# A change to a kernel

A Trainium2 kernel in raw Bass. Each change is traced through the code before it is run; then its result is given, and at the end why.

## The inputs

From the reference program:

~~~python
kernel_name = 'mk_vit_tower_cls_d2_tok_img768_r4_7e6ee8'
~~~

The reference program's inputs, by name, type and shape:

~~~text
x: float32 [64, 3, 224, 224]
cls_tok: float32 [1, 1, 192]
L0_tok_W: float32 [192, 768]
L0_tok_b: float32 [192]
L0_tok_class_token: float32 [1, 192]
L0_tok_gamma: float32 [192]
L0_tok_beta: float32 [192]
L0_attn_in_proj_w: float32 [384, 192]
L0_attn_conv_w: float32 [192, 1, 4]
L0_attn_conv_b: float32 [192]
L0_attn_dt_w: float32 [192, 192]
L0_attn_dt_b: float32 [192]
L0_attn_B_w: float32 [16, 192]
L0_attn_C_w: float32 [16, 192]
L0_attn_A_log: float32 [192, 16]
L0_attn_D_param: float32 [192]
L0_attn_out_w: float32 [192, 192]
L0_attn_ln_g: float32 [192]
L0_attn_ln_b: float32 [192]
L0_ffn_Wg: float32 [192, 4]
L0_ffn_bg: float32 [4]
L0_ffn_W1: float32 [4, 192, 768]
L0_ffn_b1: float32 [4, 768]
L0_ffn_W2: float32 [4, 768, 192]
L0_ffn_b2: float32 [4, 192]
L1_attn_W_in: float32 [192, 768]
L1_attn_W_x: float32 [384, 80]
L1_attn_W_dt: float32 [48, 384]
L1_attn_b_dt: float32 [384]
L1_attn_A_log: float32 [384, 16]
L1_attn_D_skip: float32 [384]
L1_attn_W_out: float32 [384, 192]
L1_attn_gamma: float32 [192]
L1_attn_beta: float32 [192]
L1_ffn_Wg: float32 [192, 8]
L1_ffn_W1: float32 [8, 192, 768]
L1_ffn_b1: float32 [8, 768]
L1_ffn_W2: float32 [8, 768, 192]
L1_ffn_b2: float32 [8, 192]
~~~

## The kernel

This version passes the check below. Parts that the changes do not touch are left out, as marked.

~~~python
from contextlib import ExitStack
import numpy as np
import concourse.bass as bass
from concourse import mybir
F32 = mybir.dt.float32
BF16 = mybir.dt.bfloat16
I32 = mybir.dt.int32
U32 = mybir.dt.uint32
ALU = mybir.AluOpType
ACT = mybir.ActivationFunctionType
AX = mybir.AxisListType
IMAGES = 64
# ... lines 13 to 20 left out
D = 192
F = D // 2
N_STATE = 16
HID = 768
EPS = 1e-5
BANK = 512
# ... lines 27 to 36 left out
class Signal:
    def __init__(self, nc, held, name, per=1, unit=1, primed=True):
        self.sem = held.take(nc, name)
        self.per, self.unit, self.ahead = per, unit, int(primed)
    def now(self, i, k=None):
        return (i + self.ahead) * (self.per * self.unit) + (self.per if k is None else k) * self.unit
    def before(self, i, k=None):
        return (i - 1 + self.ahead) * (self.per * self.unit) + (self.per if k is None else k) * self.unit
def prime(eng, *signals):
    for s in signals:
        eng.sem_inc(s.sem, s.per * s.unit)
class Norm:
    def __init__(self, nc, held, name):
        self.mean = Signal(nc, held, name + "_mean")
        self.centred = Signal(nc, held, name + "_centred")
        self.square = Signal(nc, held, name + "_square")
        self.var = Signal(nc, held, name + "_var")
        self.log = Signal(nc, held, name + "_log")
        self.rstd = Signal(nc, held, name + "_rstd")
# ... lines 56 to 58 left out
    return 16 * len(loads)
def mamba(nc, held, layer, dram, logits, slots, pairs):
    first = layer == 0
# ... lines 62 to 67 stand in the diff
            return ctx.enter_context(nc.sbuf_tensor(f"m{T}_{name}", shape, dt))
        def ps(name, shape):
            return ctx.enter_context(nc.psum_tensor(f"m{T}_ps_{name}", shape, F32))
        def signal(name, per=1, unit=1):
            return Signal(nc, held, f"m{T}_{name}", per, unit)
# ... lines 73 to 90 left out
        if first:
# ... lines 92 to 100 left out
            dt_w = const("dt_w", "dt_w0", [F, 2, D])
            bc_w = const("bc_w", "bc_w0", [F, 2, 32])
            gate_b = const("gate_b", "gate_b0", [ROWS, E])
        else:
            x_w = const("x_w", "x_w1", [P, C, 80])
            dt_w = const("dt_w", "dt_w1", [48, P * C])
# ... lines 107 to 120 left out
        xn = sb("xn", [F, 2, 2, COLS])
        cen = sb("cen", [F, 2, COLS])
        sq = sb("sq", [F, 2, COLS])
        logv = sb("logv", [F, COLS])
        rstd = sb("rstd", [F, COLS])
        u = sb("u", [P, 2, C, COLS])
        sz = sb("sz", [P, 2, C, COLS])
        sp_abs = sb("sp_abs", [P, C, COLS])
        sp_exp = sb("sp_exp", [P, C, COLS])
        sp_one = sb("sp_one", [P, C, COLS])
        sp_raw = sb("sp_raw", [P, C, COLS])
        dt = sb("dt", [P, 2, C, COLS])
        du = sb("du", [P, 2, C, COLS])
        bc_stack = sb("bc_stack", [96, 2, COLS], BF16)
        bc_rest = sb("bc_rest", [32, COLS])
        bc_mid = sb("bc_mid", [32, COLS], BF16)
# ... lines 137 to 140 left out
        state_c = sb("state_c", [P, RING, C, COLS])
# ... lines 142 to 149 left out
        h_keep = sb("h_keep", [F, 2, COLS])
# ... lines 151 to 156 left out
        ps_f = ps("f", [128, 2, BANK])
# ... lines 158 to 162 left out
        norms = {k: Norm(nc, held, f"m{T}_{k}") for k in (["tok"] if first else []) + ["pre", "post", "ffn"]}
        setup = held.take(nc, f"m{T}_setup")
        if first:
# ... lines 166 to 170 left out
            x_proj = signal("x_proj")
            pad_done = signal("pad_done")
            z_proj = signal("z_proj")
            z_copied = signal("z_copied")
# ... lines 175 to 184 left out
        xn_done = signal("xn_done")
        h_kept = signal("h_kept")
        u_done = signal("u_done", 2 if first else 1)
        z_done = signal("z_done")
        dt_proj = signal("dt_proj", C)
        bc_proj = signal("bc_proj")
        raw_done = signal("raw_done", C)
        abs_done = signal("abs_done")
        exp_done = signal("exp_done")
        one_done = signal("one_done")
        log_done = signal("log_done")
        corr_done = signal("corr_done")
        sum_done = signal("sum_done")
        dt_done = signal("dt_done")
        du_done = signal("du_done")
        bc_hi = signal("bc_hi")
        bc_r1 = signal("bc_r1")
        bc_m = signal("bc_m", 2)
        bc_lo = signal("bc_lo")
        b_spread = signal("b_spread", N_STATE)
        c_spread = signal("c_spread", N_STATE)
        c_copied = signal("c_copied", N_STATE)
        decayed = signal("decayed", N_STATE * C)
# ... lines 208 to 214 stand in the diff
        r_done = signal("r_done", 2)
        r_scaled = signal("r_scaled")
        affine = signal("affine", 2)
        h_out_done = signal("h_out_done")
        xf_done = signal("xf_done")
        n_turn = 2 if first else 4
        turn_slot = 12 if first else 11
# ... lines 222 to 227 left out
        half = range(2)
        def ring(n):
            return n % RING if n < N_STATE - 1 else 1
        def ring_free(sig, i, n):
# ... lines 232 to 246 stand in the diff
            load_all(sp, loads, loaded)
            prime(sp, *in_landed)
            def fetch(i, par):
                if first:
# ... lines 251 to 265 left out
        def _(pe):
# ... lines 267 to 272 left out
            else:
                prime(pe, turned, rank_proj, xz_proj)
            def average(src, bank, sig):
                for c in half:
                    mm = nc.tensor.matmul(bank[0:F, 0:COLS], avg[:, :], src[:, c, :], start=(c == 0), stop=(c == 1))
                mm.then_inc(sig.sem, 1)
            def project(bank, m0, m1, weights, src, k):
                for c in range(k):
# ... lines 281 to 296 stand in the diff
                pe.wait_ge(raw_done.sem, raw_done.before(i))
                for c in half:
                    for j in range(4):
                        mm = nc.tensor.transpose(ps_f[0:F, c, j * ROWS:(j + 1) * ROWS],
                                                 gathered[:, j, c * F:(c + 1) * F], ident[0:ROWS, 0:ROWS])
                mm.then_inc(turned.sem, 1)
            def pre_mean(i, par):
                pe.wait_ge(h_done.sem, h_done.now(i))
                average(h[:, par, :, :], ps_f[:, 0, :], norms["pre"].mean)
            def front_var(i, name):
                n = norms[name]
                pe.wait_ge(n.square.sem, n.square.now(i))
                average(sq, ps_f[:, 1, :], n.var)
            def project_both(i, par, sig):
                for c in half:
                    m = (c if sig is x_proj else C + c) * P
                    mm = project(ps_f[:, c, :], m, m + P, in_w, xn[:, par, :, :], 2)
                mm.then_inc(sig.sem, 1)
            def project_xz(i, par, q):
# ... lines 316 to 369 stand in the diff
                                pe.wait_ge(bc_hi.sem, bc_hi.now(i))
                                pe.wait_ge(bc_r1.sem, bc_r1.now(i))
                            if c == 2:
# ... lines 373 to 385 stand in the diff
                    pe.wait_ge(bc_lo.sem, bc_lo.now(i))
                    pe.wait_ge(bc_m.sem, bc_m.now(i))
                pe.wait_ge(driven.sem, driven.now(i, n) if n else driven.before(i))
                nc.tensor.matmul(ps_b[0:P, 0:COLS], select[:, n, 0:P], bc_stack[:, par, :],
                                 start=True, stop=True).then_inc(b_spread.sem, 1)
                pe.wait_ge(c_copied.sem, c_copied.now(i, n) if n else c_copied.before(i))
                nc.tensor.matmul(ps_c[0:P, 0:COLS], select[:, N_STATE + n, 0:P], bc_stack[:, par, :],
                                 start=True, stop=True).then_inc(c_spread.sem, 1)
                if n >= 2:
# ... lines 395 to 401 stand in the diff
                        pe.wait_ge(y_done.sem, y_done.now(i))
                        pe.wait_ge(gate_done.sem, gate_done.before(i))
                    else:
                        pe.wait_ge(r_done.sem, r_done.now(i, 1))
                    project(ps_k, c * F, (c + 1) * F, out_w, y, C).then_inc(out_proj.sem, 1)
                if n == 5:
                    pe.wait_ge(r_done.sem, r_done.now(i))
                    average(r, ps_k, norms["post"].mean)
                if n == 9:
                    pe.wait_ge(h_out_done.sem, h_out_done.now(i))
                    average(h_out, ps_k, norms["ffn"].mean)
                if n in (6, 10):
                    nm = norms["post" if n == 6 else "ffn"]
                    pe.wait_ge(nm.square.sem, nm.square.now(i))
                    average(sq2, ps_k, nm.var)
                t = n - turn_slot
                if 0 <= t < n_turn:
                    src = xf if t >= n_turn - 2 else h_out
                    if t == 0:
                        pe.wait_ge(norms["ffn"].log.sem, norms["ffn"].log.now(i))
# ... lines 422 to 431 left out
                if t == n_turn:
                    pe.wait_ge(rows_done.sem, rows_done.now(i))
                    for j in range(4):
                        for c in half:
# ... lines 436 to 457 stand in the diff
            act.wait_ge(ready, 1)
            prime(act, u_done, z_done, raw_done, abs_done, exp_done, log_done, bc_hi, bc_m, c_copied, decayed, affine,
                  rows_done, stored, *(n.square for n in norms.values()), *(n.log for n in norms.values()),
                  *(n.rstd for n in norms.values()))
            if first:
                prime(act, h_done, pad_done, z_copied)
# ... lines 464 to 469 left out
            def square(i, n, cen, sq):
                act.wait_ge(n.centred.sem, n.centred.now(i))
                nc.scalar.activation(sq[:], cen[:], ACT.Square).then_inc(n.square.sem, 1)
            def inverse_std(i, n, logv, rstd, bank):
                act.wait_ge(n.var.sem, n.var.now(i))
                nc.scalar.activation(logv[:, :], bank[0:F, 0:COLS], ACT.Ln, bias=eps[0:F, :]).then_inc(n.log.sem, 1)
                act.wait_ge(n.log.sem, n.log.now(i))
                nc.scalar.activation(rstd[:, :], logv[:, :], ACT.Exp, scale=-0.5).then_inc(n.rstd.sem, 1)
            def raw_dt(i, c):
# ... lines 479 to 481 left out
                nc.scalar.activation(sp_raw[:, c, :], ps_f[0:P, c % 2, 0:COLS], ACT.Identity,
                                     bias=dt_bias[:, c:c + 1]).then_inc(raw_done.sem, 1)
            def split_hi(i, par, bank):
                act.wait_ge(bc_proj.sem, bc_proj.now(i))
                nc.scalar.activation(bc_stack[0:32, par, :], ps_f[0:32, bank, 0:COLS], ACT.Copy).then_inc(bc_hi.sem, 1)
            def soft_exp(i):
                act.wait_ge(raw_done.sem, raw_done.now(i))
                nc.scalar.activation(sp_abs[:], sp_raw[:], ACT.Abs).then_inc(abs_done.sem, 1)
                act.wait_ge(abs_done.sem, abs_done.now(i))
                act.wait_ge(sum_done.sem, sum_done.before(i))
                nc.scalar.activation(sp_exp[:], sp_abs[:], ACT.Exp, scale=-1.0).then_inc(exp_done.sem, 1)
            def soft_log(i, par):
                act.preload_act_table_set("natural_log")
                act.wait_ge(one_done.sem, one_done.now(i))
                act.wait_ge(exp_done.sem, exp_done.now(i))
                nc.scalar.activation(sp_abs[:], sp_one[:], ACT.Ln).then_inc(log_done.sem, 1)
                act.preload_act_table_set("natural_log_exp_and_others")
# ... lines 499 to 532 stand in the diff
                            act.wait_ge(conv_done.sem, conv_done.now(i, 4 * c + 4))
# ... lines 534 to 572 stand in the diff
                    act.wait_ge(dt_done.sem, dt_done.now(i))
                act.wait_ge(scanned.sem, ring_free(scanned, i, n))
                for c in range(C):
                    nc.scalar.activation(
                        decay[:, ring(n), c, :].rearrange("p (m t) -> p m t", m=2)[:, :, 1:SEQ],
                        dt[:, par, c, :].rearrange("p (m t) -> p m t", m=2)[:, :, 1:SEQ],
                        ACT.Exp, scale=a_neg[:, c, n:n + 1]).then_inc(decayed.sem, 1)
# ... lines 580 to 586 stand in the diff
                    inverse_std(i, norms["post"], logv2, rstd2, ps_k)
                if n == 7:
                    act.wait_ge(r_scaled.sem, r_scaled.now(i))
                    for c in half:
                        nc.scalar.activation(normed[:, c, :], r[:, c, :], ACT.Identity, bias=ln_b[:, c:c + 1],
                                             scale=ln_g[:, c:c + 1]).then_inc(affine.sem, 1)
                if n == 9:
                    square(i, norms["ffn"], cen2, sq2)
                if n == 10:
                    inverse_std(i, norms["ffn"], logv2, rstd2, ps_k)
                t = n - turn_slot
                if 0 <= t < n_turn:
                    act.wait_ge(rows_turned.sem, rows_turned.now(i, t + 1))
                    if t == 0:
                        act.wait_ge(stored.sem, stored.before(i))
                    dst = rows if t >= n_turn - 2 else rows_h
                    nc.scalar.activation(dst[:, 2 * (t % 2):2 * (t % 2) + 2, :].rearrange("p a b -> p (a b)"),
                                         ps_k[0:ROWS, 0:2 * D], ACT.Copy).then_inc(rows_done.sem, 1)
                if n == 15:
                    if first:
                        act.wait_ge(h_out_done.sem, h_out_done.now(i))
                        act.dma_start(dram["h0"][i, :, :], h_out[:].rearrange("p a b -> p (a b)")).then_inc(stored.sem, 16)
                    act.wait_ge(rows_done.sem, rows_done.now(i))
# ... lines 610 to 633 stand in the diff
                pool.sem_inc(waited, 1)
                for j in range(4):
                    pool.indirect_dma_start(
                        out=gathered[:, j, :], out_offset=None, in_=dram["moe_out0"],
                        in_offset=bass.IndirectOffsetOnAxis(ap=slot_ix[:, j:j + 1], axis=0)).then_inc(gather_landed.sem, 16)
# ... lines 639 to 657 stand in the diff
            chain = [0]
            def link(ins):
# ... lines 660 to 686 left out
            def centre(n, i, src, cen, bank):
                dve.wait_ge(n.mean.sem, n.mean.now(i))
                nc.vector.tensor_tensor(cen[:], src, wide(bank[0:F, 0:COLS]), ALU.subtract).then_inc(n.centred.sem, 1)
            def scale(n, i, dst, cen, rstd, sig):
                dve.wait_ge(n.rstd.sem, n.rstd.now(i))
                nc.vector.tensor_tensor(dst, cen[:], wide(rstd[:, :]), ALU.mult).then_inc(sig.sem, 1)
# ... lines 693 to 700 left out
            def convolve(i, c):
                dve.wait_ge(pad_done.sem, pad_done.now(i))
                dve.wait_ge(u_done.sem, u_done.before(i))
                nc.vector.tensor_scalar(conv[:, c, :, :], x_pad[:, c, :, 0:SEQ], conv_w[:, c, 0:1], None,
                                        ALU.mult).then_inc(conv_done.sem, 1)
                for k in range(1, 4):
                    dve.wait_ge(conv_done.sem, conv_done.now(i, 4 * c + k))
                    nc.vector.scalar_tensor_tensor(
                        out=conv[:, c, :, :], in0=x_pad[:, c, :, k:k + SEQ], scalar=conv_w[:, c, k:k + 1],
                        in1=conv[:, c, :, :], op0=ALU.mult, op1=ALU.add).then_inc(conv_done.sem, 1)
            def split_rest(i, par, bank):
                dve.wait_ge(bc_hi.sem, bc_hi.now(i))
                dve.wait_ge(bc_lo.sem, bc_lo.before(i))
                nc.vector.tensor_tensor(bc_rest[:, :], ps_f[0:32, bank, 0:COLS], bc_stack[0:32, par, :],
                                        ALU.subtract).then_inc(bc_r1.sem, 1)
# ... lines 716 to 778 stand in the diff
                if n == 0:
                    dve.wait_ge(du_done.sem, du_done.now(i))
                dve.wait_ge(b_spread.sem, b_spread.now(i, n + 1))
                dve.wait_ge(scanned.sem, scanned.now(i, n - 1) if n >= 2 else scanned.before(i, N_STATE + n - 1))
                nc.vector.tensor_tensor(drive[:, n % 2, :, :], du[:, par, :, :],
                                        ps_b[0:P, 0:COLS].unsqueeze(1).to_broadcast([P, C, COLS]),
                                        ALU.mult).then_inc(driven.sem, 1)
                dve.wait_ge(driven.sem, driven.now(i, n + 1))
                dve.wait_ge(decayed.sem, decayed.now(i, C * (n + 1)))
                dve.wait_ge(weighed.sem, ring_free(weighed, i, n))
                nc.vector.tensor_tensor_scan(
                    state[:, ring(n), :, :].rearrange("p a b -> p (a b)"),
                    decay[:, ring(n), :, :].rearrange("p a b -> p (a b)"),
# ... lines 792 to 799 stand in the diff
                    for c in range(C):
                        nc.vector.scalar_tensor_tensor(out=y[:, c, :], in0=u[:, par, c, :], scalar=skip_w[:, c:c + 1],
                                                       in1=ps_y[0:P, c, 0:COLS], op0=ALU.mult,
                                                       op1=ALU.add).then_inc(skip_done.sem, 1)
                    dve.wait_ge(skip_done.sem, skip_done.now(i))
                    dve.wait_ge(z_done.sem, z_done.now(i))
                    nc.vector.tensor_tensor(y[:], y[:], sz[:, par, :, :], ALU.mult).then_inc(y_done.sem, 1)
                if n in (3, 4):
                    c = n - 3
                    dve.wait_ge(out_proj.sem, out_proj.now(i, c + 1))
                    dve.wait_ge(affine.sem, affine.before(i))
                    nc.vector.tensor_tensor(r[:, c, :], ps_k[0:F, 0:COLS], xn[:, par, c, :], ALU.add).then_inc(r_done.sem, 1)
                if n == 5:
                    dve.wait_ge(r_done.sem, r_done.now(i))
# ... lines 814 to 816 left out
                if n == 8:
                    dve.wait_ge(affine.sem, affine.now(i))
                    dve.wait_ge(stored.sem, stored.before(i))
                    dve.wait_ge(rows_turned.sem, rows_turned.before(i))
                    dve.wait_ge(h_kept.sem, h_kept.now(i))
                    nc.vector.tensor_tensor(h_out[:], h_keep[:], normed[:], ALU.add).then_inc(h_out_done.sem, 1)
                if n == 9:
                    dve.wait_ge(h_out_done.sem, h_out_done.now(i))
                    centre(ffn, i, h_out[:], cen2, ps_k)
                if n == 11:
                    dve.wait_ge(gate_proj.sem, gate_proj.before(i))
                    scale(ffn, i, xf[:], cen2, rstd2, xf_done)
                if n == turn_slot + n_turn:
# ... lines 830 to 832 left out
                    if first:
                        nc.vector.tensor_tensor(dst, src, gate_b[:, :].unsqueeze(1).to_broadcast([ROWS, 4, E]),
# ... lines 835 to 862 stand in the diff
BISECT = 24
def route(nc, held, layer, dram, logits, slots_in, slots_out, weights, expert_of):
    E, K = EXPERTS[layer], TOP[layer]
    NB = BLOCKS[layer]
    DROP = NB * COLS
    T = str(layer)
    with ExitStack() as ctx:
# ... lines 870 to 893 left out
        step = sb("step", [ROWS, 1])
        part = sb("part", [ROWS, E])
# ... lines 896 to 974 left out
        def _(dve):
# ... lines 976 to 1011 left out
            if K == 2:
# ... lines 1013 to 1024 left out
                with dve.Fori(0, BISECT) as r:
                    turn = r * 5 + start
# ... lines 1027 to 1105 left out
def moe(nc, held, layer, dram, expert_of):
    NB = BLOCKS[layer]
    T = str(layer)
    E = EXPERTS[layer]
    KC = HID // 128
    with ExitStack() as ctx:
        def sb(name, shape, dt=F32):
            return ctx.enter_context(nc.sbuf_tensor(f"e{T}_{name}", shape, dt))
        def signal(name, per=1, unit=1):
            return Signal(nc, held, f"e{T}_{name}", per, unit)
# ... lines 1116 to 1162 left out
        def _(pe):
            prime(pe, turned, hid_proj, out_proj)
            pe.wait_ge(ident_landed, 16)
            def turn(bb, b, par):
                pe.wait_ge(x_landed[par].sem, x_landed[par].now(bb))
                pe.wait_ge(x_done.sem, x_done.before(b))
                for c in (0, 1):
                    for j in range(4):
                        mm = nc.tensor.transpose(ps_x[0:F, c, j * ROWS:(j + 1) * ROWS],
                                                 x_rows[:, par, j, c * F:(c + 1) * F], ident[0:ROWS, 0:ROWS])
                mm.then_inc(turned.sem, 1)
# ... lines 1174 to 1404 left out
~~~

## The check

Each version is built for the chip and then run in the instruction-level simulator with its race detector on. The run must end, and the outputs must be finite and agree with the reference within bounds. A version can fail by a data race, a semaphore race, a deadlock, NaN or inf, wrong values, a read of memory that it has not written, or a refusal by the build. The simulator fills memory that was never written with NaN and refuses most reads of bytes that still belong to an earlier tile.

## Change 1, to the kernel above

~~~diff
--- before.py
+++ after.py
@@ -62,6 +62,8 @@
     P, C = (96, 2) if first else (128, 3)
     E = 4 if first else 8
     RING = 3
+    JOINED = (1, 3, 5, 7, 9, 11, 13, 15) if first else (3, 7, 11, 15)
+    SUMMED = [n for n in range(N_STATE) if n + 1 not in JOINED]
     T = str(layer)
     with ExitStack() as ctx:
         def sb(name, shape, dt=F32):
@@ -208,7 +210,8 @@
         driven = signal("driven", N_STATE)
         scanned = signal("scanned", N_STATE)
         weighed = signal("weighed", N_STATE)
-        summed = signal("summed", N_STATE)
+        joined = signal("joined", len(JOINED))
+        summed = signal("summed", len(SUMMED))
         skip_done = signal("skip_done", C)
         y_done = signal("y_done")
         out_proj = signal("out_proj", 2)
@@ -232,15 +235,28 @@
             if n < RING:
                 return sig.before(i, max(m for m in range(N_STATE) if ring(m) == n) + 1)
             return sig.now(i, max(m for m in range(n) if ring(m) == ring(n)) + 1)
-        def all_turns(turn, front_alone, back_alone):
+        def is_first(i):
+            return isinstance(i, int) and i == 0
+        def nothing(i, par, ih, n):
+            pass
+        def count_to(kinds, n):
+            return sum(m <= n for m in kinds)
+        def all_turns(turn, front, early, back):
             def run(eng):
-                front_alone()
-                turn(0, 0, 0, True, False)
-                with eng.Fori(0, (pairs - 2) // 2) as jj:
+                for n in range(N_STATE):
+                    early(0, 0, 0, n)
+                for n in range(N_STATE):
+                    front(0, 0, 0, n)
+                    early(1, 1, 0, n)
+                turn(0, 0, 0, 1, True, True, False)
+                with eng.Fori(0, (pairs - 4) // 2) as jj:
                     for q in (0, 1):
-                        turn(2 * jj + 1 + q, (1 + q) % 2, jj + 1, True, True)
-                turn(pairs - 1, (pairs - 1) % 2, 0, False, True)
-                back_alone()
+                        turn(2 * jj + 1 + q, (1 + q) % 2, jj + 1, jj + 1 + q, True, True, True)
+                turn(pairs - 3, 1, (pairs - 2) // 2, (pairs - 1) // 2, True, True, True)
+                turn(pairs - 2, 0, (pairs - 1) // 2, None, True, False, True)
+                turn(pairs - 1, 1, None, None, False, False, True)
+                for n in range(N_STATE):
+                    back(pairs - 1, 1, n)
             return run
         @block.sync
         def _(sp):
@@ -281,16 +297,17 @@
                     mm = nc.tensor.matmul(bank[0:m1 - m0, 0:COLS], weights[:, c, m0:m1], src[:, c, :],
                                           start=(c == 0), stop=(c == k - 1))
                 return mm
-            def embed(i, par, ih, c):
-                if c == 0:
+            def embed(i, par, ih, part):
+                if part == 0:
                     pe.wait_ge(in_landed[par].sem, in_landed[par].now(ih))
                     pe.wait_ge(bc_hi.sem, bc_hi.before(i))
                     pe.wait_ge(bc_r1.sem, bc_r1.before(i))
                     pe.wait_ge(raw_done.sem, raw_done.before(i))
-                for k in range(6):
+                for step in range(4 * part, 4 * part + 4):
+                    c, k = step // 6, step % 6
                     mm = nc.tensor.matmul(ps_f[0:F, c, 0:COLS - 4], tok_w[:, k, c * F:(c + 1) * F],
                                           patches[:, par, k, :], start=(k == 0), stop=(k == 5))
-                if c == 1:
+                if part == 2:
                     mm.then_inc(tok_done.sem, 1)
             def turn_moe_rows(i):
                 pe.wait_ge(gather_landed.sem, gather_landed.now(i))
@@ -316,54 +333,48 @@
                 if q >= 2:
                     pe.wait_ge(xz_copied.sem, xz_copied.now(i, q - 1))
                 project(ps_f[:, q % 2, :], q * P, (q + 1) * P, in_w, xn[:, par, :, :], 2).then_inc(xz_proj.sem, 1)
-            def front(i, par, ih, n):
+            def front(i, par, fh, n):
                 if first:
-                    if n == 0:
-                        embed(i, par, ih, 0)
                     if n == 1:
-                        embed(i, par, ih, 1)
-                    if n == 3:
                         pe.wait_ge(emb_done.sem, emb_done.now(i))
                         average(emb[:].rearrange("p c m t -> p c (m t)"), ps_f[:, 0, :], norms["tok"].mean)
-                    if n == 4:
+                    if n == 2:
                         front_var(i, "tok")
-                    if n == 6:
-                        pre_mean(i, par)
-                    if n == 7:
-                        front_var(i, "pre")
-                    if n == 9:
-                        pe.wait_ge(xn_done.sem, xn_done.now(i))
-                        project_both(i, par, x_proj)
-                    if n == 10:
-                        pe.wait_ge(pad_done.sem, pad_done.now(i))
-                        project_both(i, par, z_proj)
-                    if n == 12:
-                        pe.wait_ge(z_copied.sem, z_copied.now(i))
-                        pe.wait_ge(u_done.sem, u_done.now(i))
-                        for c in half:
-                            project(ps_f[:, c, :], c * P, (c + 1) * P, dt_w, u[:, par, :, :], C).then_inc(dt_proj.sem, 1)
-                    if n == 13:
-                        pe.wait_ge(raw_done.sem, raw_done.now(i, 1))
-                        project(ps_f[:, 0, :], 0, 32, bc_w, u[:, par, :, :], C).then_inc(bc_proj.sem, 1)
-                else:
-                    if n == 2:
-                        turn_moe_rows(i)
                     if n == 4:
                         pre_mean(i, par)
                     if n == 5:
                         front_var(i, "pre")
                     if n == 7:
                         pe.wait_ge(xn_done.sem, xn_done.now(i))
-                    if n in (7, 8, 9):
-                        project_xz(i, par, 2 * (n - 7))
-                        project_xz(i, par, 2 * (n - 7) + 1)
+                        project_both(i, par, x_proj)
+                    if n == 8:
+                        pe.wait_ge(pad_done.sem, pad_done.now(i))
+                        project_both(i, par, z_proj)
+                    if n == 10:
+                        pe.wait_ge(z_copied.sem, z_copied.now(i))
+                        pe.wait_ge(u_done.sem, u_done.now(i))
+                        for c in half:
+                            project(ps_f[:, c, :], c * P, (c + 1) * P, dt_w, u[:, par, :, :], C).then_inc(dt_proj.sem, 1)
                     if n == 11:
+                        pe.wait_ge(raw_done.sem, raw_done.now(i, 1))
+                        project(ps_f[:, 0, :], 0, 32, bc_w, u[:, par, :, :], C).then_inc(bc_proj.sem, 1)
+                else:
+                    if n == 1:
+                        pre_mean(i, par)
+                    if n == 2:
+                        front_var(i, "pre")
+                    if n == 5:
+                        pe.wait_ge(xn_done.sem, xn_done.now(i))
+                    if n in (5, 6, 7):
+                        project_xz(i, par, 2 * (n - 5))
+                        project_xz(i, par, 2 * (n - 5) + 1)
+                    if n == 9:
                         pe.wait_ge(xz_copied.sem, xz_copied.now(i))
                         pe.wait_ge(u_done.sem, u_done.now(i))
                         project(ps_f[:, 0, :], 0, 48, x_w, u[:, par, :, :], C).then_inc(rank_proj.sem, 1)
                         project(ps_f[:, 1, :], 48, 80, x_w, u[:, par, :, :], C).then_inc(bc_proj.sem, 1)
-                    if n in (12, 13):
-                        for c in ((0, 1) if n == 12 else (2,)):
+                    if n in (10, 11):
+                        for c in ((0, 1) if n == 10 else (2,)):
                             if c == 0:
                                 pe.wait_ge(rank_copied.sem, rank_copied.now(i))
                             if c == 1:
@@ -373,13 +384,23 @@
                                 pe.wait_ge(raw_done.sem, raw_done.now(i, 1))
                             nc.tensor.matmul(ps_f[0:P, c % 2, 0:COLS], dt_w[:, c * P:(c + 1) * P], low_rank[:, :],
                                              start=True, stop=True).then_inc(dt_proj.sem, 1)
+            def early(i, par, ih, n):
+                if first and n >= 13:
+                    embed(i, par, ih, n - 13)
+                if not first and n == 15:
+                    turn_moe_rows(i)
             def sum_states(i, n):
-                pe.wait_ge(weighed.sem, weighed.now(i, n + 1))
-                if n == 0:
+                if n not in SUMMED:
+                    return
+                if n in JOINED:
+                    pe.wait_ge(joined.sem, joined.now(i, count_to(JOINED, n)))
+                else:
+                    pe.wait_ge(weighed.sem, weighed.now(i, n + 1))
+                if n == SUMMED[0]:
                     pe.wait_ge(skip_done.sem, skip_done.before(i))
                 for c in range(C):
                     mm = nc.tensor.matmul(ps_y[0:P, c, 0:COLS], ident[0:P, 0:P], state_c[:, ring(n), c, :],
-                                          start=(n == 0), stop=(n == N_STATE - 1))
+                                          start=(n == SUMMED[0]), stop=(n == SUMMED[-1]))
                 mm.then_inc(summed.sem, 1)
             def scan(i, par, n, has_back):
                 if n == 0:
@@ -395,7 +416,7 @@
                     sum_states(i, n - 2)
                 elif has_back:
                     sum_states(i - 1, N_STATE - 2 + n)
-            def back(i, n):
+            def back(i, par, n):
                 if n in (3, 4):
                     c = n - 3
                     if c == 0:
@@ -436,22 +457,20 @@
                             mm = nc.tensor.matmul(ps_k[0:ROWS, j * E:(j + 1) * E], xf[:, c, j * ROWS:(j + 1) * ROWS],
                                                   gate_w[:, c, :], start=(c == 0), stop=(c == 1))
                     mm.then_inc(gate_proj.sem, 1)
-            def front_alone():
-                for n in range(N_STATE):
-                    front(0, 0, 0, n)
-            def turn(i, par, fh, has_front, has_back):
+            def turn(i, par, fh, eh, has_front, has_early, has_back):
                 for n in range(N_STATE):
                     scan(i, par, n, has_back)
                     if has_back:
-                        back(i - 1, n)
+                        back(i - 1, 1 - par, n)
                     if has_front:
                         front(i + 1, 1 - par, fh, n)
-            def back_alone():
-                for n in range(N_STATE):
-                    if n < 2:
-                        sum_states(pairs - 1, N_STATE - 2 + n)
-                    back(pairs - 1, n)
-            all_turns(turn, front_alone, back_alone)(pe)
+                    if has_early:
+                        early(i + 2, par, eh, n)
+            def last_back(i, par, n):
+                if n < 2:
+                    sum_states(i, N_STATE - 2 + n)
+                back(i, par, n)
+            all_turns(turn, front, early, last_back)(pe)
         @block.scalar
         def _(act):
             act.wait_ge(loaded, n_loads)
@@ -499,34 +518,35 @@
                 act.wait_ge(bc_r1.sem, bc_r1.now(i))
                 nc.scalar.activation(bc_mid[:, :], bc_rest[:, :], ACT.Copy).then_inc(bc_m.sem, 1)
                 nc.scalar.activation(bc_stack[32:64, par, :], bc_rest[:, :], ACT.Copy).then_inc(bc_m.sem, 1)
-            def front(i, par, n):
+            def front(i, par, fh, n):
                 pre = norms["pre"]
                 if first:
+                    if n == 1:
+                        square(i, norms["tok"], cen, sq)
+                    if n == 2:
+                        inverse_std(i, norms["tok"], logv, rstd, ps_f[:, 1, :])
                     if n == 3:
-                        square(i, norms["tok"], cen, sq)
-                    if n == 4:
-                        inverse_std(i, norms["tok"], logv, rstd, ps_f[:, 1, :])
-                    if n == 5:
                         act.wait_ge(tok_scaled.sem, tok_scaled.now(i))
-                        act.wait_ge(h_kept.sem, h_kept.before(i - 1))
+                        if not is_first(i):
+                            act.wait_ge(h_kept.sem, h_kept.before(i - 1))
                         for c in half:
                             nc.scalar.activation(
                                 h[:, par, c, :].rearrange("p (m t) -> p m t", m=2)[:, :, 1:SEQ],
                                 emb[:, c, :, 1:SEQ], ACT.Identity, bias=tok_beta[:, c:c + 1],
                                 scale=tok_g[:, c:c + 1]).then_inc(h_done.sem, 1)
-                    if n == 6:
+                    if n == 4:
                         square(i, pre, cen, sq)
+                    if n == 5:
+                        inverse_std(i, pre, logv, rstd, ps_f[:, 1, :])
                     if n == 7:
-                        inverse_std(i, pre, logv, rstd, ps_f[:, 1, :])
-                    if n == 9:
                         act.wait_ge(x_proj.sem, x_proj.now(i))
                         act.wait_ge(conv_done.sem, conv_done.before(i))
                         nc.scalar.activation(x_pad[:, :, :, 3:], ps_f[0:F, :, 0:COLS].rearrange(
                             "p c (m t) -> p c m t", m=2), ACT.Copy).then_inc(pad_done.sem, 1)
-                    if n == 10:
+                    if n == 8:
                         act.wait_ge(z_proj.sem, z_proj.now(i))
                         nc.scalar.activation(sz[:, par, :, :], ps_f[0:P, :, 0:COLS], ACT.Copy).then_inc(z_copied.sem, 1)
-                    if n == 11:
+                    if n == 9:
                         act.wait_ge(z_copied.sem, z_copied.now(i))
                         nc.scalar.activation(sz[:, par, :, :], sz[:, par, :, :], ACT.Silu).then_inc(z_done.sem, 1)
                         for c in range(C):
@@ -534,39 +554,39 @@
                             nc.scalar.activation(u[:, par, c, :], conv[:, c, :, :].rearrange("p m t -> p (m t)"),
                                                  ACT.Silu, bias=conv_b[:, c:c + 1]).then_inc(u_done.sem, 1)
                         act.preload_act_table_set("natural_log_exp_and_others")
-                    if n == 12:
+                    if n == 10:
                         raw_dt(i, 0)
                         raw_dt(i, 1)
-                    if n == 13:
+                    if n == 11:
                         split_hi(i, par, 0)
                         soft_exp(i)
                 else:
-                    if n == 4:
+                    if n == 1:
                         square(i, pre, cen, sq)
-                    if n == 5:
+                    if n == 2:
                         inverse_std(i, pre, logv, rstd, ps_f[:, 1, :])
-                    if n in (7, 8, 9):
-                        for q in (2 * (n - 7), 2 * (n - 7) + 1):
+                    if n in (5, 6, 7):
+                        for q in (2 * (n - 5), 2 * (n - 5) + 1):
                             act.wait_ge(xz_proj.sem, xz_proj.now(i, q + 1))
                             dst = u if q < C else sz
                             nc.scalar.activation(dst[:, par, q % C, :], ps_f[0:P, q % 2, 0:COLS],
                                                  ACT.Copy).then_inc(xz_copied.sem, 1)
-                    if n == 10:
+                    if n == 8:
                         act.wait_ge(xz_copied.sem, xz_copied.now(i))
                         nc.scalar.activation(u[:, par, :, :], u[:, par, :, :], ACT.Silu).then_inc(u_done.sem, 1)
                         nc.scalar.activation(sz[:, par, :, :], sz[:, par, :, :], ACT.Silu).then_inc(z_done.sem, 1)
                         act.preload_act_table_set("natural_log_exp_and_others")
-                    if n == 11:
+                    if n == 9:
                         act.wait_ge(rank_proj.sem, rank_proj.now(i))
                         nc.scalar.activation(low_rank[:, :], ps_f[0:48, 0, 0:COLS], ACT.Copy).then_inc(rank_copied.sem, 1)
                         split_hi(i, par, 1)
-                    if n == 12:
+                    if n == 10:
                         raw_dt(i, 0)
                         raw_dt(i, 1)
-                    if n == 13:
+                    if n == 11:
                         raw_dt(i, 2)
                         soft_exp(i)
-                if n == 14:
+                if n == 12:
                     soft_log(i, par)
             def scan(i, par, n):
                 if n == 0:
@@ -580,7 +600,7 @@
                 act.wait_ge(c_spread.sem, c_spread.now(i, n + 1))
                 act.wait_ge(weighed.sem, ring_free(weighed, i, n))
                 nc.scalar.activation(c_sb[:, ring(n), :], ps_c[0:P, 0:COLS], ACT.Copy).then_inc(c_copied.sem, 1)
-            def back(i, n):
+            def back(i, par, n):
                 if n == 5:
                     square(i, norms["post"], cen2, sq2)
                 if n == 6:
@@ -610,24 +630,18 @@
                     if not first:
                         act.dma_start(dram["h1"][i, :, :], rows_h[:].rearrange("p a b -> p (a b)")).then_inc(stored.sem, 16)
                     act.dma_start(dram[f"xf{T}"][i, :, :], rows[:].rearrange("p a b -> p (a b)")).then_inc(stored.sem, 16)
-            def front_alone():
-                for n in range(N_STATE):
-                    front(0, 0, n)
-            def turn(i, par, fh, has_front, has_back):
+            def turn(i, par, fh, eh, has_front, has_early, has_back):
                 for n in range(N_STATE):
                     scan(i, par, n)
                     if has_back:
-                        back(i - 1, n)
+                        back(i - 1, 1 - par, n)
                     if has_front:
-                        front(i + 1, 1 - par, n)
-            def back_alone():
-                for n in range(N_STATE):
-                    back(pairs - 1, n)
-            all_turns(turn, front_alone, back_alone)(act)
+                        front(i + 1, 1 - par, fh, n)
+            all_turns(turn, front, nothing, back)(act)
             act.wait_ge(stored.sem, stored.now(pairs - 1))
         @block.gpsimd
         def _(pool):
-            prime(pool, weighed)
+            prime(pool, weighed, joined)
             def gather(i):
                 pool.wait_ge(ix_done.sem, ix_done.now(i))
                 pool.wait_ge(turned.sem, turned.before(i))
@@ -639,19 +653,25 @@
             def scan(i, n):
                 pool.wait_ge(scanned.sem, scanned.now(i, n + 1))
                 pool.wait_ge(c_copied.sem, c_copied.now(i, n + 1))
-                pool.wait_ge(summed.sem, ring_free(summed, i, n))
+                last = max(m for m in (range(N_STATE) if n < RING else range(n)) if ring(m) == ring(n))
+                used, k = (joined, count_to(JOINED, last + 1)) if last + 1 in JOINED else (summed, count_to(SUMMED, last))
+                pool.wait_ge(used.sem, used.before(i, k) if n < RING else used.now(i, k))
                 nc.gpsimd.tensor_tensor(state_c[:, ring(n), :, :], state[:, ring(n), :, :],
                                         c_sb[:, ring(n), :].unsqueeze(1).to_broadcast([P, C, COLS]),
                                         ALU.mult).then_inc(weighed.sem, 1)
-            def front_alone():
-                if not first:
-                    gather(0)
-            def turn(i, par, fh, has_front, has_back):
+                if n in JOINED:
+                    pool.wait_ge(weighed.sem, weighed.now(i, n + 1))
+                    nc.gpsimd.tensor_tensor(state_c[:, ring(n), :, :], state_c[:, ring(n), :, :],
+                                            state_c[:, ring(n - 1), :, :], ALU.add).then_inc(joined.sem, 1)
+            def early(i, par, ih, n):
+                if not first and n == 8:
+                    gather(i)
+            def turn(i, par, fh, eh, has_front, has_early, has_back):
                 for n in range(N_STATE):
                     scan(i, n)
-                    if n == 0 and has_front and not first:
-                        gather(i + 1)
-            all_turns(turn, front_alone, lambda: None)(pool)
+                    if has_early:
+                        early(i + 2, par, eh, n)
+            all_turns(turn, lambda i, par, ih, n: None, early, lambda i, par, n: None)(pool)
         @block.vector
         def _(dve):
             nc.vector.memset(eps[:, :], EPS).then_inc(ready, 1)
@@ -716,63 +736,71 @@
             def one_plus(i):
                 dve.wait_ge(exp_done.sem, exp_done.now(i))
                 nc.vector.tensor_scalar(sp_one[:], sp_exp[:], 1.0, None, ALU.add).then_inc(one_done.sem, 1)
-            def time_steps(i, par):
-                dve.wait_ge(one_done.sem, one_done.now(i))
-                nc.vector.scalar_tensor_tensor(out=sp_exp[:], in0=sp_one[:], scalar=1.0, in1=sp_exp[:],
-                                               op0=ALU.subtract, op1=ALU.subtract).then_inc(corr_done.sem, 1)
-                dve.wait_ge(corr_done.sem, corr_done.now(i))
-                dve.wait_ge(log_done.sem, log_done.now(i))
-                nc.vector.tensor_tensor(sp_abs[:], sp_abs[:], sp_exp[:], ALU.subtract).then_inc(sum_done.sem, 1)
-                dve.wait_ge(sum_done.sem, sum_done.now(i))
-                nc.vector.scalar_tensor_tensor(out=dt[:, par, :, :], in0=sp_raw[:], scalar=0.0, in1=sp_abs[:],
-                                               op0=ALU.max, op1=ALU.add).then_inc(dt_done.sem, 1)
-                dve.wait_ge(bc_m.sem, bc_m.now(i))
-                nc.vector.tensor_tensor(bc_stack[64:96, par, :], bc_rest[:, :], bc_mid[:, :],
-                                        ALU.subtract).then_inc(bc_lo.sem, 1)
-                dve.wait_ge(dt_done.sem, dt_done.now(i))
-                dve.wait_ge(u_done.sem, u_done.now(i))
-                nc.vector.tensor_tensor(du[:, par, :, :], dt[:, par, :, :], u[:, par, :, :], ALU.mult).then_inc(du_done.sem, 1)
+            def norm_stream(i, par):
+                if not is_first(i):
+                    dve.wait_ge(r_done.sem, r_done.before(i - 1))
+                scale(norms["pre"], i, xn[:, par, :, :], cen, rstd, xn_done)
+            def time_steps(i, par, n):
+                if n == 12:
+                    dve.wait_ge(one_done.sem, one_done.now(i))
+                    nc.vector.scalar_tensor_tensor(out=sp_exp[:], in0=sp_one[:], scalar=1.0, in1=sp_exp[:],
+                                                   op0=ALU.subtract, op1=ALU.subtract).then_inc(corr_done.sem, 1)
+                if n == 13:
+                    dve.wait_ge(corr_done.sem, corr_done.now(i))
+                    dve.wait_ge(log_done.sem, log_done.now(i))
+                    nc.vector.tensor_tensor(sp_abs[:], sp_abs[:], sp_exp[:], ALU.subtract).then_inc(sum_done.sem, 1)
+                    dve.wait_ge(sum_done.sem, sum_done.now(i))
+                    nc.vector.scalar_tensor_tensor(out=dt[:, par, :, :], in0=sp_raw[:], scalar=0.0, in1=sp_abs[:],
+                                                   op0=ALU.max, op1=ALU.add).then_inc(dt_done.sem, 1)
+                if n == 14:
+                    dve.wait_ge(bc_m.sem, bc_m.now(i))
+                    nc.vector.tensor_tensor(bc_stack[64:96, par, :], bc_rest[:, :], bc_mid[:, :],
+                                            ALU.subtract).then_inc(bc_lo.sem, 1)
+                    dve.wait_ge(dt_done.sem, dt_done.now(i))
+                    dve.wait_ge(u_done.sem, u_done.now(i))
+                    nc.vector.tensor_tensor(du[:, par, :, :], dt[:, par, :, :], u[:, par, :, :],
+                                            ALU.mult).then_inc(du_done.sem, 1)
             def front(i, par, fh, n):
                 pre = norms["pre"]
                 hp = h[:, par, :, :]
                 if first:
                     tok = norms["tok"]
                     e = emb[:].rearrange("p c m t -> p c (m t)")
-                    if n == 2:
+                    if n == 0:
                         add_positions(i)
-                    if n == 3:
+                    if n == 1:
                         dve.wait_ge(emb_cls.sem, emb_cls.now(i))
                         dve.wait_ge(emb_done.sem, emb_done.now(i))
                         centre(tok, i, e, cen, ps_f[:, 0, :])
-                    if n == 5:
+                    if n == 3:
                         scale(tok, i, e, cen, rstd, tok_scaled)
+                    if n == 4:
+                        centre(pre, i, hp, cen, ps_f[:, 0, :])
                     if n == 6:
-                        centre(pre, i, hp, cen, ps_f[:, 0, :])
+                        norm_stream(i, par)
+                    if n == 7:
+                        convolve(i, 0)
                     if n == 8:
-                        scale(pre, i, xn[:, par, :, :], cen, rstd, xn_done)
-                    if n == 9:
-                        convolve(i, 0)
-                    if n == 10:
                         convolve(i, 1)
-                    if n == 13:
+                    if n == 11:
                         split_rest(i, par, 0)
                         one_plus(i)
                 else:
-                    if n == 3:
+                    if n == 0:
                         dve.wait_ge(turned.sem, turned.now(i))
                         dve.wait_ge(in_landed[par].sem, in_landed[par].now(fh))
                         nc.vector.tensor_tensor(hp, hp, ps_f[0:F, :, 0:COLS], ALU.add).then_inc(h_done.sem, 1)
-                    if n == 4:
+                    if n == 1:
                         dve.wait_ge(h_done.sem, h_done.now(i))
                         centre(pre, i, hp, cen, ps_f[:, 0, :])
-                    if n == 6:
-                        scale(pre, i, xn[:, par, :, :], cen, rstd, xn_done)
+                    if n == 4:
+                        norm_stream(i, par)
+                    if n == 9:
+                        split_rest(i, par, 1)
                     if n == 11:
-                        split_rest(i, par, 1)
-                    if n == 13:
                         one_plus(i)
-                if n == 15:
-                    time_steps(i, par)
+                if n in (12, 13, 14):
+                    time_steps(i, par, n)
             def slot_indices(i):
                 nc.vector.tensor_copy(slot_ix[:, :], slots[:, bass.ds(i * 4, 4)]).then_inc(ix_done.sem, 1)
             def scan(i, par, n):
@@ -792,8 +820,6 @@
                     drive[:, n % 2, :, :].rearrange("p a b -> p (a b)"), 0.0, ALU.mult, ALU.add).then_inc(scanned.sem, 1)
             def back(i, par, n):
                 post, ffn = norms["post"], norms["ffn"]
-                if n == 0:
-                    nc.vector.tensor_copy(h_keep[:], h[:, par, :, :]).then_inc(h_kept.sem, 1)
                 if n == 2:
                     dve.wait_ge(summed.sem, summed.now(i))
                     dve.wait_ge(out_proj.sem, out_proj.before(i))
@@ -835,28 +861,24 @@
                                                 ALU.add).then_inc(gate_done.sem, 1)
                     else:
                         nc.vector.tensor_copy(dst, src).then_inc(gate_done.sem, 1)
-            def front_alone():
-                if not first:
-                    slot_indices(0)
+            def early(i, par, ih, n):
+                if not first and n == 7:
+                    slot_indices(i)
+            def turn(i, par, fh, eh, has_front, has_early, has_back):
                 for n in range(N_STATE):
-                    front(0, 0, 0, n)
-            def turn(i, par, fh, has_front, has_back):
-                if has_front and not first:
-                    slot_indices(i + 1)
-                for n in range(N_STATE):
-                    if n == 0 and has_back:
-                        back(i - 1, 1 - par, 0)
                     if n == 2 and has_back:
                         back(i - 1, 1 - par, 2)
                     scan(i, par, n)
-                    if has_back and n not in (0, 2):
+                    if has_back and n != 2:
                         back(i - 1, 1 - par, n)
+                    if n == 10:
+                        dve.wait_ge(h_out_done.sem, h_out_done.before(i))
+                        nc.vector.tensor_copy(h_keep[:], h[:, par, :, :]).then_inc(h_kept.sem, 1)
                     if has_front:
                         front(i + 1, 1 - par, fh, n)
-            def back_alone():
-                for n in range(N_STATE):
-                    back(pairs - 1, (pairs - 1) % 2, n)
-            all_turns(turn, front_alone, back_alone)(dve)
+                    if has_early:
+                        early(i + 2, par, eh, n)
+            all_turns(turn, front, early, back)(dve)
 TOP = (1, 2)
 EXPERTS = (4, 8)
 BLOCKS = tuple(TOKENS * TOP[t] // COLS + EXPERTS[t] - 1 for t in (0, 1))
~~~

### Trace

1. Hunks in order.
- JOINED and SUMMED are new per layer; signal `joined` is new, and `summed` now counts len(SUMMED).
- `all_turns` has a new schedule: early two pairs ahead, front one ahead.
- PE: embed splits into three parts of four matmuls (ps_f banks 0, 1), front slots move earlier, `early` holds embed and turn_moe_rows, `sum_states` skips states.
- ACT: front slots move earlier; the h_kept wait is skipped for i = 0.
- Pool: a new slot wait and an in-place add on state_c; gather moves to n = 8, two pairs ahead.
- DVE: `norm_stream` waits on r_done, time_steps splits over n = 12..14, the h_keep copy moves to n = 10, slot_indices to n = 7.

2. Schedule. IMAGES is 64; with pairs = 32 the loop has 14 trips. Turn 0 runs front(1) and early(2) with eh = 1. For jj = 0 the turns are 1 (par 1, fh 1, eh 1 for pair 3) and 2 (par 0, fh 1 for pair 3, eh 2 for pair 4). For jj = 13 they are turns 27 and 28; the last has eh 15 for pair 30. Turn 29 has fh 15 (pair 30) and eh 15 (pair 31), turn 30 has fh 15 (pair 31), and turn 31 has neither. Each ih equals pair // 2, and each pair gets one front and one early. The indices agree.

3. SUMMED. Layer 0: JOINED is the odds, SUMMED is 1,3,..,15 (8). Layer 1: JOINED is 3,7,11,15, SUMMED lacks 2,6,10,14 (12). Each skipped state is added by the Pool into its successor, so all 16 reach ps_y. `start=(n == SUMMED[0])` fires once per bank, and 15 is the stop. DVE waits `summed.now(i)`, the full count. PE's `sum_states(i - 1, 14)` returns, and 15 is summed at n = 1 of the next turn. No term is lost.

4. Can the Pool overwrite a state_c slot still in use? Slots: n % 3, except 15 in slot 1.
- Layer 0: n=0 has last 12, 13 is in JOINED, so `joined.before(i, 7)`. n=1 has last 15: `summed.before(i, 8)`. n=2 has last 14: joined 8. n=3 has last 0: joined 1. n=4 has last 1: summed 1. n=15 has last 13: summed count 7.
- Layer 1: n=0 has last 12: summed count 10 (0,1,3,4,5,7,8,9,11,12). n=5 has last 2: joined 1. n=6 has last 3: summed 3.
Each wait names the slot's actual last reader. At i = 0 the values are at most the primed per: `prime(pool, weighed, joined)` supplies joined. The prime of summed is in the omitted PE lines, but uses `s.per`, so it follows the new count.

5. The new add reads what the previous Pool instruction wrote. The Trainium skill's GPSIMD page says consecutive Pool instructions are not a barrier between cores. `pool.wait_ge(weighed.sem, weighed.now(i, n + 1))` gates it and also covers n-1. Operands are SBUF, legal for the Pool. PE reads a joined slot only after `joined.now(...)`, so never between weigh and add.

6. Does this make a cycle? In layer 0 the Pool at n=4 needs the sum of 1, issued by PE at n=3 after driven 3 and c_copied 3. DVE's drive 2 and ACT's copy 2 need only older weighed values. PE at n=3 also waits `skip_done.before(i)`, incremented by DVE at n=2 after `summed.now(i-1)`, which PE gives at n=1. At n=15 the Pool needs the sum of 13, issued by PE at n=15 after driven 15 (drive 14). No cycle.

7. Can embed(i+2) at turn i, n = 13..15 overwrite a live ps_f? It waits bc_hi, bc_r1 and raw_done of i+1, all produced at n = 10, 11. Those are the final readers. Steps 0..11 give c=0 k 0..5, then c=1 k 0..5; tok_done comes on the last. The next writer of bank 0 is the tok mean at n=1, after emb_done. For layer 1, turn_moe_rows at n=15 waits for raw_done of i+1, while bc's bank 1 was released by the waits before dt_proj c=1. The rows are read at n=0 under `turned.now(i)`, and pre_mean waits h_done.

8. slot_indices has no wait: could slot_ix be rewritten under a gather? In turn i it serves i+2 at n=7. DVE passed `turned.now(i+1)` at n=0, and PE raised turned after gather_landed of i+1. At the start, early(0) is followed by front(0), n=0, before early(1), n=7. The DMA has landed. Gather(i+2) at n=8 waits for ix_done and turned of i+1, so gathered is free.

9. The h_keep copy at turn i, n=10 waits `h_out_done.before(i)`; h_out of i-1 was issued at n=8, so there is no stall. back(i) reads h_keep at turn i+1, n=8 after `h_kept.now(i)`. At i = 0 the level is the prime, which every now() of this signal already presumes. ACT overwrites h[par] for i+2 at turn i+1, n=3 after h_kept of i. For i=1 the level is 1, primed; i=0 is skipped. The fetch waits of layer 1 are omitted; its h_kept now rises earlier, not later.

10. Front now writes u, sz and xn closer to the old readers. xn[par] of i-2 is read by r adds at n=3,4 of turn i-1. norm_stream is at n=4 (layer 1), after back(4) in DVE's order, and waits `r_done.before(i - 1)`, the full two adds of i-2. For sz and u: their readers at n=2 precede y_done, PE waits y_done before out_proj, the r add waits out_proj, xn_done follows r_done, and ACT's writes follow x/xz_proj. That chain covers layer 1's earlier u and sz writes at n=5..7. In layer 0 sz comes at n=8, u at n=9, under the same chain.

11. Order over engines in front. Layer 0: add at n=0, mean 1, variance 2, scale and h 3, mean 4, variance 5, xn 6, x 7, z 8, silu 9, dt 10, bc 11. DVE convolves at 7 and 8 and ACT reads conv at 9. DVE n=11 needs exp_done from ACT n=11, itself on PE n=11's bc_proj. ACT n=12 needs one_done from n=11. Layer 1: PE n=10 needs bc_r1 from DVE n=9, which needs bc_hi from ACT n=9. All waits look back or to a placed earlier item of the same n.

12. time_steps splits: corr at 12 reads sp_one and sp_exp; 13 waits corr_done and log_done; 14 waits bc_m, dt_done and u_done. Each same-engine dependency keeps its semaphore. The last item is before the next turn's drive, which waits du_done; PE waits bc_lo.

13. Weighing. Every reuse traced has a direct or chained wait. Riskiest is the in-place join with its mixed slot waits, closed by `used.before(i, k) if n < RING else used.now(i, k)` together with the weighed wait. Remaining doubt lies in the omitted sync-engine fetch, omitted emb waits and the semaphore budget for one more signal. The forecast is a pass.

Verdict before the run: it passes the check (chance of passing: 84 in 100).

### Result

The version passed the check.

## Why change 1 passed

A near version failed with a data race:

~~~text
RaceCondition: Single-core race (core 0)
WRITE(m1_xn) without proper synchronization with prior op READ(m1_xn) which is DVE instruction #2424, but this WRITE is only synchronized with DVE instructions through #2422.
Prior Instruction I-9441 : DVE TensorTensor wait:S[m1_affine]>=R[DVE_tmp_9400] out=[dt.float32@m1_r_set:[[792, 96], [1, 396]]] in=[dt.float32@m1_ps_k_set:[[512, 96], [1, 396]], dt.float32@m1_xn_set:[[1584, 96], [1, 396]]] op=AluOpType.add  update:S[m1_r_done]++1
[cut]
~~~

From that version to this one (the hunks that bear on the fault; 5 others are left out):

~~~diff
--- before.py
+++ after.py
@@ -734,4 +737,8 @@
                 dve.wait_ge(exp_done.sem, exp_done.now(i))
                 nc.vector.tensor_scalar(sp_one[:], sp_exp[:], 1.0, None, ALU.add).then_inc(one_done.sem, 1)
+            def norm_stream(i, par):
+                if not is_first(i):
+                    dve.wait_ge(r_done.sem, r_done.before(i - 1))
+                scale(norms["pre"], i, xn[:, par, :, :], cen, rstd, xn_done)
             def time_steps(i, par, n):
                 if n == 12:
@@ -787,6 +794,6 @@
                         dve.wait_ge(h_done.sem, h_done.now(i))
                         centre(pre, i, hp, cen, ps_f[:, 0, :])
-                    if n == 3:
-                        scale(pre, i, xn[:, par, :, :], cen, rstd, xn_done)
+                    if n == 4:
+                        norm_stream(i, par)
                     if n == 9:
                         split_rest(i, par, 1)
~~~

In layer 1 the easiest break is `xn[:, par]`. During turn i, `front(i + 1, 1 - par, ...)` writes the half that `back(i - 1, 1 - par, n)` still reads in `nc.vector.tensor_tensor(r[:, c, :], ps_k[0:F, 0:COLS], xn[:, par, c, :], ALU.add)` at n = 3 and n = 4.

The near version wrote it at n = 3 with no wait on `r_done`. The message names this: WRITE(m1_xn) ordered with DVE only through #2422, the earlier READ being #2424, an add that increments `m1_r_done`. That add is likely the c = 0 one, since the offset is not printed. By the code, the c = 1 add at n = 4 would also have come after the overwrite and read the wrong pair; that consequence is not run.

This version places `norm_stream(i, par)` at n = 4, after `back`, and waits `r_done.before(i - 1)`. For front pair p this is the full count of p - 2, both adds; for p = 1 it is 2, the prime. The move alone would leave the c = 1 add unordered.

The deciding rule comes from the message: issue order on DVE does not order the write behind the read. The Trainium skill's VectorE page measures the same-engine read-after-write case, not this write-after-read.

On a chip. No chip run of this version is shown, and a pass in the simulator leaves that open.

The trace in hindsight. The forecast was right. Step 10 decided it: it put both adds at n = 3 and 4, `norm_stream` after `back(4)`, and the wait at "the full two adds of i-2", then carried that chain to `u` and `sz`.

Steps 3 and 4 recount: 8 and 12 summed states, slot counts 7, 8, 8, 1, 1, 7 and 10, 1, 3. Step 13 ranked the in-place join as riskiest, while the near run broke at `xn`, which step 10 had closed.

Step 2 took pairs = 32 as given, step 4 rested on the left-out prime of `summed`, and step 9 on the left-out fetch. The pass settles these and the semaphore budget for the simulator and build only.

To carry over. When a pipelined stage is moved earlier and writes a parity half that an older pair still reads, check that it is issued after the last of those reads and also behind a wait that covers all of them (on their full count, or through a chain as for `u` and `sz`) or an explicit drain, even when both are on VectorE.
